# A change to a kernel

A Trainium2 kernel in raw Bass. Each change is traced through the code before it is run; then its result is given, and at the end why.

## The inputs

From the reference program:

~~~python
kernel_name = 'mk_cond_seq_d4_seqx_r8_96ba7b'
~~~

The reference program's inputs, by name, type and shape:

~~~text
x: float32 [16, 128, 128]
itok_B_0_7: int32 [16]
itok_B_6_14: int32 [16]
condB_theta: float32 [16]
condB_phi: float32 [16]
itok_B_0_15: int32 [16]
L0_cond_Wi: float32 [8, 128, 512]
L0_cond_bi: float32 [8, 512]
L0_cond_Wo: float32 [8, 512, 128]
L0_cond_bo: float32 [8, 128]
L0_cond_gamma: float32 [8, 128]
L0_cond_beta: float32 [8, 128]
L1_cond_ln_g: float32 [128]
L1_cond_ln_b: float32 [128]
L1_cond_subj_emb: float32 [32, 64]
L1_cond_hyp_w1: float32 [64, 128]
L1_cond_hyp_b1: float32 [128]
L1_cond_hyp_w2: float32 [128, 128]
L1_cond_hyp_b2: float32 [128]
L1_cond_sty_w1: float32 [128, 64]
L1_cond_sty_b1: float32 [64]
L1_cond_sty_w2: float32 [64, 256]
L1_cond_sty_b2: float32 [256]
L1_cond_router_w: float32 [128, 8]
L1_cond_exp_w1: float32 [8, 128, 512]
L1_cond_exp_b1: float32 [8, 512]
L1_cond_exp_w2: float32 [8, 512, 128]
L1_cond_exp_b2: float32 [8, 128]
L3_cond_down_W: float32 [32, 128]
L3_cond_down_b: float32 [32]
L3_cond_up_W: float32 [128, 32]
L3_cond_up_b: float32 [128]
L3_cond_expert_W: float32 [16, 32, 32]
L3_cond_expert_b: float32 [16, 32]
L3_cond_domain_emb: float32 [16, 32]
L3_cond_ln_gamma: float32 [128]
L3_cond_ln_beta: float32 [128]
~~~

## The kernel

This version passes the check below. Parts that the changes do not touch are left out, as marked.

~~~python
from contextlib import ExitStack
import concourse.bass as bass
from concourse import mybir
F32 = mybir.dt.float32
BF16 = mybir.dt.bfloat16
I32 = mybir.dt.int32
U32 = mybir.dt.uint32
ALU = mybir.AluOpType
ACT = mybir.ActivationFunctionType
AX = mybir.AxisListType
P = 128
ROUND = 12582912.0
TWO_PI_HI = 6.28125
TWO_PI_LO = 0.0019353071795864769
PI = 3.1415925
def small_layout(sizes):
    at, cols = {}, 0
    for name, width in sizes:
        at[name] = (cols, width)
        cols += width
    return at, cols
def conditional_layers_kernel(nc, x, ids3, l0_wi, l0_wo, l0_rows, small_in, exp_w1, exp_w2, exp_b2,
                              l3_w, l3_rows, out, small_sizes, subjects):
    NB, S, D = x.shape
    E0, _, FF = l0_wi.shape
    E1 = exp_w1.shape[0]
    at, small_cols = small_layout(small_sizes)
    NS = subjects
    SE, SH, SM = (at[name][1] for name in ("emb", "hyp_w1", "sty_w1"))
    E3, A, _ = l3_w.shape
    FC = FF // P
    GS = 4
    NG = NB // GS
    GW = GS * D
    TOPK = 2
    HALVES = 2
    HB = NB // HALVES
    HG = NG // HALVES
    KT = TOPK * HB
    BL = (TOPK * HB * S + E1 * (P - 1)) // P
    NBLK = HALVES * BL
    MT = E3 + 2
    W0_SLOTS = 6
    RING, YRING, TRING, WRING = 5, 4, 3, 3
    WARM_START, WARM_ROUTE, WARM_BLOCKS, WARM_L3 = 1, 0, 0, 0
    UNITS = [(GS * g, GS) for g in range(HG)] + [(b, 2) for b in range(GS * HG, NB, 2)]
    NU = len(UNITS)
    assert S == P and D == P and GW == 512 and FC * P == 512
    h_dram = [nc.dram_tensor(f"h_rows{h}", (HB * P, D), F32, kind="Internal").ap() for h in range(HALVES)]
    y_dram = [nc.dram_tensor(f"slot_rows{h}", (BL * P, D), F32, kind="Internal").ap() for h in range(HALVES)]
    with ExitStack() as ctx:
        def sb(name, shape, dt=F32):
            return ctx.enter_context(nc.sbuf_tensor(name, shape, dt))
        def sem(name):
            return ctx.enter_context(nc.semaphore(name))
        bank = [ctx.enter_context(nc.psum_tensor(f"bank{i}", [P, 512], F32)) for i in range(8)]
        ident = sb("ident", [P, P])
        behind = sb("behind", [P, P], BF16)
        ones_bf = sb("ones_bf", [P, P], BF16)
        ones_row = sb("ones_row", [1, MT])
        warm = sb("warm", [1, MT])
        minus_half = sb("minus_half", [P, GS])
        col_i = sb("col_i", [P, P], I32)
        col_f = sb("col_f", [P, P])
        col_bf = sb("col_bf", [P, P], BF16)
        part_i = sb("part_i", [P, 1], I32)
        part_f = sb("part_f", [P, 1])
        scan_mask = sb("scan_mask", [P, E1, HB])
        ids = sb("ids", [NS, 3, NB], I32)
        ids_f = sb("ids_f", [NS, 3, NB])
        pick_l0 = sb("pick_l0", [E0, NB])
# ... lines 72 to 82 left out
        S_SIGN = col["sign"]
# ... lines 84 to 149 left out
        src_p = sb("src_p", [P, BL])
        src_i = sb("src_i", [P, NBLK], I32)
        exp_cmp = sb("exp_cmp", [1, BL, E1])
        exp_f = sb("exp_f", [1, BL])
        exp_i = sb("exp_i", [1, NBLK], I32)
        soft = sb("soft", [P, NB, 8])
        soft_in = sb("soft_in", [P, NB, 8])
        soft_s = sb("soft_s", [P, 4, NB])
        gates = sb("gates", [P, TOPK, NB])
        w1 = sb("w1", [P, E1, FF])
        w2 = sb("w2", [P, E1, FC, D])
        b2_tab = sb("b2_tab", [P, E1, D])
        got = sb("got", [P, RING, D])
        gotT = sb("gotT", [P, TRING, P])
        w1_now = sb("w1_now", [P, WRING, FF])
        hid = sb("hid", [P, 2, FC, P])
        y_blk = sb("y_blk", [P, YRING, D])
        dwT = part("down_T", P)
        dwT_sw = part("down_T_swapped", P)
# ... lines 169 to 185 left out
        nmr3 = sb("nmr3", [P, 2 * GS])
        assert NG * TOPK * GS * D <= 2 * W0_SLOTS * FF
        y_in = w0_place[:, 0:NG * TOPK * GS * D].rearrange("p (g k t d) -> p g k t d", g=NG, k=TOPK, t=GS)
        rot = x_sb
# ... lines 190 to 194 left out
        place = lambda u: UNITS[u][0] % (2 * GS)
        unit = lambda u: range(UNITS[u][1])
        there = lambda u: slice(place(u), place(u) + UNITS[u][1])
        wide = lambda u: slice(place(u) * P, (place(u) + UNITS[u][1]) * P)
        earlier = lambda u: next(v for v in range(u - 1, -1, -1)
                                 if place(v) <= place(u) < place(v) + UNITS[v][1]) if UNITS[u][0] >= 2 * GS else None
        samples_to = lambda u: sum(n for _, n in UNITS[:u + 1])
        l_ids = sem("l_ids")
        l_x = [sem(f"l_x{g}") for g in range(NG)]
        l_bo = sem("l_bo")
        l_w0 = [sem(f"l_w0_{s}") for s in range(W0_SLOTS)]
        l_rows0 = [sem(f"l_rows0_{g}") for g in range(NG)]
        l_small = sem("l_small")
        l_rows3 = sem("l_rows3")
        l_w1 = sem("l_w1")
        l_w3 = sem("l_w3")
        l_m3 = sem("l_m3")
        l_y = [sem(f"l_y{u}") for u in range(NU)]
        st_h = [sem(f"st_h{g}") for g in range(NG)]
        st_y = [sem(f"st_y{i}") for i in range(YRING)]
        gat = [sem(f"gat{i}") for i in range(RING)]
        s_out = [sem(f"s_out{u}") for u in range(NU)]
        k_pool = sem("k_pool")
        k_dve = sem("k_dve")
# ... lines 219 to 221 left out
        v_ids = sem("v_ids")
        v_midx = sem("v_midx")
        p_pro = sem("p_pro")
        v_pro = sem("v_pro")
# ... lines 226 to 228 left out
        a_trig = sem("a_trig")
        v_rot = sem("v_rot")
        p_xT = sem("p_xT")
        a_xT = sem("a_xT")
# ... lines 233 to 259 left out
        v_slot = sem("v_slot")
        v_exp = sem("v_exp")
        p_m3 = sem("p_m3")
        a_m3 = sem("a_m3")
        v_smax = sem("v_smax")
        a_sexp = sem("a_sexp")
        v_gate = sem("v_gate")
        p_gT = sem("p_gT")
        a_gT = sem("a_gT")
        v_w1 = sem("v_w1")
        p_u = sem("p_u")
        a_hid = sem("a_hid")
        p_y = sem("p_y")
        v_y = sem("v_y")
        v_u3 = sem("v_u3")
        p_uT = sem("p_uT")
        a_uT = sem("a_uT")
        p_dn3 = sem("p_dn3")
        a_gelu3 = sem("a_gelu3")
# ... lines 279 to 285 left out
        class Chain:
            def __init__(self, eng, s):
                self.eng, self.s, self.n = eng, s, 0
            def do(self, ins):
                self.n += 1
                return ins.then_inc(self.s, 1)
            def settle(self):
                self.eng.wait_ge(self.s, self.n)
            def wait_for(self, count):
                self.eng.wait_ge(self.s, count)
# ... lines 296 to 298 left out
        up_bank = lambda i: bank[1 + i % 2]
# ... lines 300 to 302 left out
        RANK = HB * E1
# ... lines 304 to 317 left out
        def _(sp):
            sp.dma_start(ids[:].rearrange("p k b -> p (k b)"), row(ids3).to_broadcast([NS, 3 * NB])).then_inc(l_ids, 16)
            sp.wait_ge(l_ids, 16)
            for b in range(NB):
                e = sp.value_load(ids[0:1, 0, b:b + 1], min_val=0, max_val=E0 - 1)
                slot_ = b % W0_SLOTS
                if b >= W0_SLOTS:
                    sp.wait_ge(p_down, b - W0_SLOTS + 1)
                sp.dma_start(wi[:, slot_, :], l0_wi[bass.ds(e, 1)].rearrange("o h i -> h (o i)"))\
                    .then_inc(l_w0[slot_], 16)
                sp.dma_start(wo[:, slot_, :, :], l0_wo[bass.ds(e, 1)].rearrange("o (c p) h -> p (o c) h", p=P))\
                    .then_inc(l_w0[slot_], 16)
                sp.dma_start(rows0[:, b].rearrange("p i d -> p (i d)"),
                             l0_rows[bass.ds(e, 1), 1:3].rearrange("o i d -> o (i d)").to_broadcast([P, 2 * D]))\
                    .then_inc(l_rows0[b // GS], 16)
                if b == W0_SLOTS - 1:
                    sp.dma_start(w3[:], l3_w.rearrange("e o a -> o e a")).then_inc(l_w3, 16)
            for i in range(E1):
                sp.dma_start(w1[:, i, :], exp_w1[i]).then_inc(l_w1, 16)
                sp.dma_start(w2[:, i], exp_w2[i].rearrange("(c p) d -> p c d", p=P)).then_inc(l_w1, 16)
            sp.dma_start(b2_tab[:], exp_b2.rearrange("(o e) d -> o e d", o=1).to_broadcast([P, E1, D]))\
                .then_inc(l_w1, 16)
            sp.wait_ge(v_bias, 1)
            sp.dma_start(m3[A:A + 1, :, :], bias3[:]).then_inc(l_m3, 16)
            for n in range(NBLK):
                sp.wait_ge(v_y, n + 1)
                m = n % BL
                sp.dma_start(y_dram[n // BL][m * P:(m + 1) * P], y_blk[:, n % YRING, :]).then_inc(st_y[n % YRING], 16)
            for u in range(NU):
                b, n = UNITS[u]
                sp.wait_ge(v_o3, u + 1)
                sp.dma_start(out[b:b + n].rearrange("b s d -> s b d"), o3[:, there(u), :]).then_inc(s_out[u], 16)
            for u in range(NU):
                sp.wait_ge(s_out[u], 16)
        @block.gpsimd
        def _(pool):
            g_ = nc.gpsimd
            ch = Chain(pool, gc)
            g_.memset(ones_row[:], 1.0).then_inc(k_pool, 1)
            g_.memset(ident[:], 0.0).then_inc(k_pool, 1)
            g_.iota(col_i[:], [[1, P]], base=0, channel_multiplier=0).then_inc(k_pool, 1)
            g_.iota(part_i[:], [[0, 1]], base=0, channel_multiplier=1).then_inc(k_pool, 1)
            pool.wait_ge(k_pool, 4)
            g_.affine_select(out=ident[:], in_=ident[:], compare_op=ALU.not_equal, fill=1.0, base=0,
                             pattern=[[-1, P]], channel_multiplier=1).then_inc(k_pool, 1)
            g_.memset(minus_half[:], -0.5).then_inc(k_pool, 1)
            g_.memset(ones_bf[:], 1.0).then_inc(k_pool, 1)
            g_.memset(behind[:], -1.0).then_inc(k_pool, 1)
            g_.memset(scan_mask[:], 1.0).then_inc(k_pool, 1)
            g_.memset(a3[:], 1.0).then_inc(k_pool, 1)
            pool.wait_ge(k_pool, 10)
            g_.affine_select(out=behind[:], in_=behind[:], compare_op=ALU.is_ge, fill=0.0, base=0,
                             pattern=[[-1, P]], channel_multiplier=1).then_inc(k_pool, 1)
            g_.memset(scan_mask[:, :, 0:1], 0.0).then_inc(k_pool, 1)
            over_tokens = lambda v: v.rearrange("p (b o) -> p b o", o=1).to_broadcast([P, GS, P])
            def add_bo(g):
                pool.wait_ge(a_xT, g + 1)
                if g == 0:
                    pool.wait_ge(v_pro, 1)
                if g >= 2:
                    pool.wait_ge(p_sum, g - 1)
                g_.tensor_tensor(xbT[:, g % 2].rearrange("p (b s) -> p b s", b=GS),
                                 xT[:, g % 2].rearrange("p (b s) -> p b s", b=GS),
                                 over_tokens(bo_cols[:, GS * g:GS * (g + 1)]), ALU.add).then_inc(g_xbo, 1)
            def power(kind, g):
                pool.wait_ge(v_var[kind], g + 1)
                g_.tensor_tensor(rstd[:, kind, g % 2, :], veps[:, kind, g % 2, :], minus_half[:], ALU.pow)\
                    .then_inc(g_rstd[kind], 1)
            def scale_shift(g):
                pool.wait_ge(v_l0, g + 1)
                bs = slice(GS * g, GS * (g + 1))
                ch.do(g_.tensor_tensor(zg[:, g % 2], z0[:, g % 2], rows0[:, bs, 0, :], ALU.mult))
                ch.settle()
                g_.tensor_tensor(x1[:, bs, :], zg[:, g % 2], rows0[:, bs, 1, :], ALU.add).then_inc(g_x1, 1)
            def hot_tiles(h):
                pool.wait_ge(v_tmp, h + 1)
                if h > 0:
                    pool.wait_ge(p_inv, h)
                g_.tensor_tensor(hot_blk[:, :, 1, :].rearrange("p (k t) n -> p k t n", k=TOPK),
                                 hot_tmp[:].rearrange("p (k t) n -> p k t n", k=TOPK),
                                 col_bf[:, 0:HB].rearrange("p (o t q) -> p o t q", o=1, q=1)
                                 .to_broadcast([P, TOPK, HB, BL]), ALU.mult).then_inc(g_hot, 1)
            def gather(n):
                if n >= RING:
                    pool.wait_ge(p_gT, n - RING + 1)
                g_.indirect_dma_start(got[:, n % RING, :], None, h_dram[n // BL],
                                      bass.IndirectOffsetOnAxis(ap=src_i[:, n:n + 1], axis=0))\
                    .then_inc(gat[n % RING], 16)
            def stored(h):
                pool.wait_ge(v_slot, h + 1)
                for i in range(YRING):
                    pool.wait_ge(st_y[i], 16 * len(range(i, (h + 1) * BL, YRING)))
            def fetch_row(u, t, k):
                h, j = t // HB, k * HB + t % HB
                g_.indirect_dma_start(y_in[:, t // GS, k, t % GS, :], None, y_dram[h],
                                      bass.IndirectOffsetOnAxis(ap=slot_i[:, h, j:j + 1], axis=0))\
                    .then_inc(l_y[u], 16)
            def rows_of(u):
                return [(u, t, k) for t in range(UNITS[u][0], UNITS[u][0] + UNITS[u][1]) for k in range(TOPK)]
            def fetch(u):
                for row_ in rows_of(u):
                    fetch_row(*row_)
            def power3(u):
                pool.wait_ge(v_var3, u + 1)
                g_.tensor_tensor(rs3[:, there(u)], ve3[:, there(u)], minus_half[:, 0:UNITS[u][1]], ALU.pow)\
                    .then_inc(g_rstd3, 1)
            add_bo(0)
# ... lines 425 to 437 left out
            scale_shift(2)
            hot_tiles(0)
            pool.wait_ge(v_idx, 1)
            pool.wait_ge(st_h[0], 16)
            pool.wait_ge(st_h[1], 16)
            for n in range(BL):
                gather(n)
                if n == 1:
                    power(0, 3)
                if n == 4:
                    power(1, 2)
                if n == 6:
                    power(1, 3)
                if n == 10:
                    power(2, 2)
                if n == 12:
                    power(2, 3)
            hot_tiles(1)
            pool.wait_ge(v_idx, 2)
            pool.wait_ge(st_h[2], 16)
            pool.wait_ge(st_h[3], 16)
            for n in range(BL, BL + RING):
                gather(n)
            stored(0)
            first_half = rows_of(0) + rows_of(1)
            for n in range(BL + RING, NBLK):
                gather(n)
                if n - BL - RING < len(first_half):
                    fetch_row(*first_half[n - BL - RING])
            power3(0)
            power3(1)
            stored(1)
            fetch(2)
            for u in range(3, NU):
                fetch(u)
            for u in range(2, NU):
                power3(u)
        @block.scalar
        def _(act):
            a_ = nc.scalar
            def load_x(g):
                act.dma_start(x_sb[:, GS * g:GS * (g + 1), :],
                              x[GS * g:GS * (g + 1)].rearrange("b s d -> s b d")).then_inc(l_x[g], 16)
            def evac_xT(g):
                act.wait_ge(p_xT, g + 1)
                if g >= 2:
                    act.wait_ge(p_up, GS * (g - 1))
                    act.wait_ge(g_xbo, g - 1)
                a_.activation(xT[:, g % 2, :], x_bank[:], ACT.Copy).then_inc(a_xT, 1)
            def film_h(g, first=0, past=GS):
                if first == 0:
                    act.wait_ge(v_film, g + 1)
                    if g >= 2:
                        act.wait_ge(p_rt, g - 1)
                for k in range(first, past):
                    a_.activation(hT[:, g % 2, k * P:(k + 1) * P], z_bank(g)[:, k * P:(k + 1) * P],
                                  ACT.Identity, bias=film[:, g % 2, 1, k:k + 1],
                                  scale=film[:, g % 2, 0, k:k + 1]).then_inc(a_hT, 1)
# ... lines 496 to 504 left out
            def expert0(b):
                return act.value_load(ids[0:1, 0, b:b + 1], min_val=0, max_val=E0 - 1)
# ... lines 507 to 548 left out
            def hot_rows(h):
                act.wait_ge(v_tmp, h + 1)
                if h > 0:
                    act.wait_ge(p_inv, h)
                a_.activation(hot_blk[:, :, 0, :], hot_tmp[:], ACT.Identity, scale=part_f[:, 0:1]).then_inc(a_hot, 1)
# ... lines 554 to 563 left out
            def transposed(n):
                act.wait_ge(p_gT, n + 1)
                if n >= TRING:
                    act.wait_ge(p_u, n - TRING + 1)
                a_.activation(gotT[:, n % TRING, :], got_bank(n), ACT.Copy).then_inc(a_gT, 1)
            def block_expert(n):
                return act.value_load(exp_i[0:1, n:n + 1], min_val=0, max_val=E1 - 1)
            def hidden(n, e):
                act.wait_ge(p_u, n + 1)
                if n >= 2:
                    act.wait_ge(p_y, n - 1)
                for c in range(FC):
                    last = a_.activation(hid[:, n % 2, c, :], up_bank(n)[:, c * P:(c + 1) * P], ACT.Relu,
                                         bias=cols[:, bass.ds(e * FC + (R_B1 + c), 1)])
                last.then_inc(a_hid, 1)
            def evac_uT(u):
                act.wait_ge(p_uT, u + 1)
                if earlier(u) is not None:
                    act.wait_ge(p_res3, earlier(u) + 1)
                a_.activation(uT[:, wide(u)], uT_bank[u][:, 0:UNITS[u][1] * P], ACT.Copy).then_inc(a_uT, 1)
            def gelu3(u):
                act.wait_ge(p_dn3, u + 1)
                if earlier(u) is not None:
                    act.wait_ge(p_up3, earlier(u) + 1)
                a_.activation(a3[0:A, wide(u)], dn3_bank[u][0:A, 0:UNITS[u][1] * P], ACT.Gelu,
                              bias=cols[0:A, R_DB:R_DB + 1]).then_inc(a_gelu3, 1)
            def norm3(u):
                act.wait_ge(v_nmr3, u + 1)
                if earlier(u) is not None:
                    act.wait_ge(v_o3, earlier(u) + 1)
                for k in unit(u):
                    i = place(u) + k
                    last = a_.activation(z3[:, i, :], o3_bank[u][:, k * P:(k + 1) * P], ACT.Identity,
                                         bias=nmr3[:, i:i + 1], scale=rs3[:, i:i + 1])
                last.then_inc(a_z3, 1)
            act.wait_ge(v_exp, 1)
            transposed(0)
            transposed(1)
            e = block_expert(0)
            for k in range(NBLK):
                hidden(k, e)
                if k + 1 == BL:
                    act.wait_ge(v_exp, 2)
                if k + 1 < NBLK:
                    e = block_expert(k + 1)
                if k + 2 < NBLK:
                    transposed(k + 2)
                if k == 7:
# ... lines 612 to 619 left out
                if k == 11:
                    store_rows(3)
                if k == 15:
                    hot_rows(1)
                if k == 14:
                    act.wait_ge(v_smax, 1)
                    a_.activation(soft[:], soft_in[:], ACT.Exp).then_inc(a_sexp, 1)
                if k == 17:
                    a_.activation(warm[:], ones_row[:], ACT.Gelu).then_inc(ac, 1)
                if k == 35:
                    evac_uT(0)
                if k == 36:
                    gelu3(0)
                if k == 43:
                    evac_uT(1)
                if k == 44:
                    gelu3(1)
                if k == 45:
                    norm3(0)
            norm3(1)
            for u in range(2, NU):
                evac_uT(u)
                gelu3(u)
            for u in range(2, NU):
                norm3(u)
        @block.tensor
        def _(pe):
            t_ = nc.tensor
            def mm(out_, lhsT, rhs, start=True, stop=True):
                return t_.matmul(out_, lhsT, rhs, start=start, stop=stop)
            def keep_warm(n, place, rhs):
                for _ in range(n):
                    mm(place[:, 0:rhs.shape[1]], ident[:], rhs).then_inc(p_warm, 1)
            def x_transposes(g):
                pe.wait_ge(l_x[g], 16)
                if g >= 1:
                    pe.wait_ge(a_xT, g)
                for k in range(GS):
                    last = t_.transpose(x_bank[:, k * P:(k + 1) * P], x_sb[:, GS * g + k, :], ident[:])
                last.then_inc(p_xT, 1)
# ... lines 660 to 725 left out
            def rank(h):
                pe.wait_ge(v_top, HG * (h + 1))
                flat = both[h][:].rearrange("p e t -> p (e t)")
                mm(rank_in, behind[:], flat)
                mm(rank_all, ones_bf[:], flat).then_inc(p_rank, 1)
            def inverse(h):
                pe.wait_ge(g_hot, h + 1)
                pe.wait_ge(a_hot, h + 1)
                for j in range(KT):
                    if j % 4 == 0:
                        pe.wait_ge(v_hot, 4 * h + j // 4 + 1)
                    last = mm(inv_bank[:, 0:2 * BL], hot_in[:, j, :],
                              hot_blk[:, j].rearrange("p a n -> p (a n)"), start=(j == 0), stop=(j == KT - 1))
                last.then_inc(p_inv, 1)
# ... lines 740 to 769 left out
                if e == 0:
                    pe.wait_ge(a_hT, 2 * GS)
                if e == GS:
                    pe.wait_ge(a_gelu, NB)
                if e == 3 * GS:
                    pe.wait_ge(a_hrow, 2)
                last = mm(m3_bank[e // GS][0:A, (e % GS) * D:(e % GS + 1) * D], w3[:, e, :], uwT)
                if e % GS == GS - 1:
                    last.then_inc(p_m3, 1)
            pe.wait_ge(l_w1, 16 * (2 * E1 + 1))
            pe.wait_ge(a_m3, 3)
            keep_warm(WARM_ROUTE, up_bank(0), w1[:, 0, :])
            pe.wait_ge(v_bias, 1)
            inverse(0)
            def rows_T(n):
                pe.wait_ge(gat[n % RING], 16 * (n // RING + 1))
                if n >= 4:
                    pe.wait_ge(v_y, n - 3)
                t_.transpose(got_bank(n), got[:, n % RING, :], ident[:]).then_inc(p_gT, 1)
            def blk_up(n):
                pe.wait_ge(a_gT, n + 1)
                pe.wait_ge(v_w1, n + 1)
                if n >= 2:
                    pe.wait_ge(a_hid, n - 1)
                for c in range(FC):
                    last = mm(up_bank(n)[:, c * P:(c + 1) * P], w1_now[:, n % WRING, c * P:(c + 1) * P],
                              gotT[:, n % TRING, :])
                last.then_inc(p_u, 1)
            def blk_down(n, e):
                pe.wait_ge(a_hid, n + 1)
                pe.wait_ge(a_gT, min(n + 3, NBLK))
                if n >= NBLK - 2:
                    pe.wait_ge(v_y, n - 1)
                for c in range(FC):
                    last = mm(y_bank(n), hid[:, n % 2, c, :],
                              w2[:, bass.ds(e, 1), c, :].rearrange("p o d -> p (o d)"),
                              start=(c == 0), stop=(c == FC - 1))
                last.then_inc(p_y, 1)
            def l3_T(u):
                for v in used_by(uT_bank, u):
                    pe.wait_ge(a_uT, v + 1)
                for k in unit(u):
                    pe.wait_ge(v_u3, UNITS[u][0] + k + 1)
                    last = t_.transpose(uT_bank[u][:, k * P:(k + 1) * P], u_b[:, place(u) + k, :], ident[:])
                last.then_inc(p_uT, 1)
            def l3_down(u):
                pe.wait_ge(a_uT, u + 1)
                for v in used_by(dn3_bank, u):
                    pe.wait_ge(a_gelu3, v + 1)
                for k in unit(u):
                    i = place(u) + k
                    last = mm(dn3_bank[u][0:A, k * P:(k + 1) * P], dw_rot[:, UNITS[u][0] + k, :],
                              uT[:, i * P:(i + 1) * P])
                last.then_inc(p_dn3, 1)
            def l3_residual(u):
                for v in used_by(o3_bank, u):
                    pe.wait_ge(a_z3, v + 1)
                for k in unit(u):
                    i = place(u) + k
                    last = mm(o3_bank[u][:, k * P:(k + 1) * P], uT[:, i * P:(i + 1) * P], rot[:, UNITS[u][0] + k, :],
                              start=(k == 0), stop=False)
                last.then_inc(p_res3, 1)
            def l3_up(u):
                b, n = UNITS[u]
                pe.wait_ge(a_gelu3, u + 1)
                for k in unit(u):
                    i = place(u) + k
                    e = pe.value_load(m_idx[0:1, b + k:b + k + 1], min_val=0, max_val=MT - 1)
                    last = mm(o3_bank[u][:, k * P:(k + 1) * P], a3[:, i * P:(i + 1) * P],
                              m3[:, bass.ds(e, 1), :].rearrange("p o d -> p (o d)"), start=False, stop=(k == n - 1))
                last.then_inc(p_up3, 1)
            pe.wait_ge(v_exp, 1)
            pe.wait_ge(a_m3, 5)
            keep_warm(WARM_BLOCKS, up_bank(0), w1[:, 0, :])
            pe.wait_ge(v_l0, NG)
            rows_T(0)
            rows_T(1)
            for k in range(NBLK + 1):
                if k == BL + 1:
                    pe.wait_ge(v_exp, 2)
                if k >= 1:
                    e = pe.value_load(exp_i[0:1, k - 1:k], min_val=0, max_val=E1 - 1)
                if k < NBLK:
                    blk_up(k)
                if k >= 1:
                    blk_down(k - 1, e)
                if k + 2 < NBLK:
                    rows_T(k + 2)
                if k == 3:
                    z_transposes(2)
                if k == 5:
                    z_transposes(3)
                if k == 9:
                    route(2)
                if k == 11:
                    route(3)
                if k == 13:
                    rank(1)
                if k == 18:
                    inverse(1)
                if k == 35:
                    pe.wait_ge(l_m3, 16)
                    pe.wait_ge(v_rot, 1)
                    pe.wait_ge(v_midx, 1)
                    l3_T(0)
                if k == 36:
                    l3_down(0)
                    l3_residual(0)
                if k == 37:
                    l3_up(0)
                if k == 43:
                    l3_T(1)
                if k == 44:
                    l3_down(1)
                    l3_residual(1)
                if k == 45:
                    l3_up(1)
            for u in range(2, NU):
                l3_T(u)
                l3_down(u)
                l3_residual(u)
                l3_up(u)
        @block.vector
        def _(dve):
            v_ = nc.vector
            ch = Chain(dve, vc)
            do, settle = ch.do, ch.settle
            dve.wait_ge(k_pool, 5)
            v_.tensor_copy(col_f[:], col_i[:]).then_inc(k_dve, 1)
# ... lines 899 to 921 left out
            settle()
            v_.tensor_tensor(m_idx[:], clip, gap, ALU.add).then_inc(v_midx, 1)
            dve.wait_ge(p_pro, 1)
            do(v_.tensor_copy(bo_cols[:], q_bo))
# ... lines 926 to 963 left out
            def film_gain():
                dve.wait_ge(a_soft, 1)
                do(v_.tensor_tensor(film_g[:], g_pos[:], g_ln[:], ALU.add))
                settle()
            def stats(kind, g, src):
                before = ch.n
                for k in range(GS):
                    do(v_.bn_stats(st[:, kind, g % 2, k, :], src(k)))
                for k in range(GS):
                    ch.wait_for(before + k + 1)
                    do(v_.bn_aggr(mv[:, kind, g % 2, k, :], st[:, kind, g % 2, k, :]))
                settle()
            def l0_stats(g):
                dve.wait_ge(p_sum, g + 1)
                stats(0, g, lambda k: down_bank(g)[:, k * P:(k + 1) * P])
                v_.tensor_scalar(veps[:, 0, g % 2, :], mv[:, 0, g % 2, :, 1], 1e-12, None, ALU.add)\
                    .then_inc(v_var[0], 1)
# ... lines 981 to 989 left out
            def l0_centre_scale(g):
                dve.wait_ge(l_rows0[g], 16 * GS)
                for k in range(GS):
                    last = v_.scalar_tensor_tensor(
                        out=z0[:, g % 2, k, :], in0=down_bank(g)[:, k * P:(k + 1) * P],
                        scalar=mv[:, 0, g % 2, k, 0:1], in1=rows0[:, GS * g + k, 0, :],
                        op0=ALU.subtract, op1=ALU.mult)
                last.then_inc(v_l0, 1)
            def l0_spread_shift(g):
                dve.wait_ge(g_rstd[0], g + 1)
                dve.wait_ge(v_l0, g + 1)
                for k in range(GS):
                    do(v_.scalar_tensor_tensor(
                        out=x1[:, GS * g + k, :], in0=z0[:, g % 2, k, :], scalar=rstd[:, 0, g % 2, k:k + 1],
                        in1=rows0[:, GS * g + k, 1, :], op0=ALU.mult, op1=ALU.add))
                settle()
            def l1_stats(g):
                if g % 2 == 0:
                    dve.wait_ge(g_x1, g // 2 + 1)
                stats(1, g, lambda k: x1[:, GS * g + k, :])
                v_.tensor_scalar(veps[:, 1, g % 2, :], mv[:, 1, g % 2, :, 1], 1e-5, None, ALU.add)\
                    .then_inc(v_var[1], 1)
            def l1_norm(g):
                dve.wait_ge(g_rstd[1], g + 1)
                if g >= 2:
                    dve.wait_ge(p_zT, g - 1)
                for k in range(GS):
                    v_.tensor_scalar(z1[:, g % 2, k, :], x1[:, GS * g + k, :], mv[:, 1, g % 2, k, 0:1],
                                     rstd[:, 1, g % 2, k:k + 1], ALU.subtract, ALU.mult).then_inc(v_z1, 1)
# ... lines 1019 to 1040 left out
            def top2(g):
# ... lines 1042 to 1046 left out
                for k in range(GS):
                    ch.wait_for(before + k + 1)
                    do(v_.max_index(top_i[:, k, :], top_v[:, GS * g + k, :], logit_bank[:, k * E1:(k + 1) * E1]))
                settle()
# ... lines 1051 to 1072 left out
            def sort_slots(h):
                do(v_.scalar_tensor_tensor(out=pos[:], in0=blk_start[:].rearrange("p (e o) -> p e o", o=1)
                                           .to_broadcast([P, E1, HB]), scalar=float(P), in1=pos[:],
                                           op0=ALU.mult, op1=ALU.add))
                settle()
                do(v_.tensor_tensor(slot_e[:].rearrange("p k e t -> p k (e t)"),
                                    pick[h][:].rearrange("p k e t -> p k (e t)"),
                                    pos[:].rearrange("p (o e) t -> p o (e t)", o=1).to_broadcast([P, TOPK, E1 * HB]),
                                    ALU.mult))
                settle()
                do(v_.tensor_reduce(slot[:].rearrange("p (k t) -> p k t", k=TOPK),
                                    slot_e[:].rearrange("p k e t -> p k t e"), AX.X, ALU.add))
                settle()
                do(v_.tensor_scalar(blk_of[:], slot[:], -(P - 1) / 2, 1.0 / P, ALU.add, ALU.mult))
                settle()
                do(v_.tensor_scalar(blk_of[:], blk_of[:], ROUND, -ROUND, ALU.add, ALU.add))
                settle()
                do(v_.scalar_tensor_tensor(out=in_blk[:], in0=blk_of[:], scalar=-float(P), in1=slot[:],
                                           op0=ALU.mult, op1=ALU.add))
                do(v_.tensor_copy(blk_of_bf[:], blk_of[:]))
                settle()
            def hot_blocks(h):
                if h > 0:
                    dve.wait_ge(p_inv, h)
                    dve.wait_ge(g_hot, h)
                    dve.wait_ge(a_hot, h)
                v_.tensor_tensor(hot_tmp[:], col_bf[:, 0:BL].rearrange("p (o n) -> p o n", o=1)
                                 .to_broadcast([P, KT, BL]),
                                 blk_of_bf[:].rearrange("p (j o) -> p j o", o=1).to_broadcast([P, KT, BL]),
                                 ALU.is_equal).then_inc(v_tmp, 1)
            def hot_slots(first, past):
                for j in range(first, past):
                    last = v_.tensor_scalar(hot_in[:, j, :], col_bf[:], in_blk[:, j:j + 1], None, ALU.is_equal)
                    if j % 4 == 3:
                        last.then_inc(v_hot, 1)
            def block_experts(h):
                v_.tensor_copy(slot_i[:, h, :], slot[:]).then_inc(v_slot, 1)
                do(v_.tensor_tensor(exp_cmp[:], col_f[0:1, 0:BL].rearrange("p (n o) -> p n o", o=1)
                                    .to_broadcast([1, BL, E1]),
                                    blk_end[0:1, :].rearrange("p (o e) -> p o e", o=1).to_broadcast([1, BL, E1]),
                                    ALU.is_ge))
                settle()
                do(v_.tensor_reduce(exp_f[:], exp_cmp[:], AX.X, ALU.add))
                settle()
                v_.tensor_scalar(exp_i[:, h * BL:(h + 1) * BL], exp_f[:], float(E1 - 1), None, ALU.min)\
                    .then_inc(v_exp, 1)
            def sources(h):
                dve.wait_ge(p_inv, h + 1)
                do(v_.tensor_copy(src_p[:], inv_bank[:, 0:BL]))
                settle()
                v_.scalar_tensor_tensor(out=src_i[:, h * BL:(h + 1) * BL], in0=inv_bank[:, BL:2 * BL],
                                        scalar=float(P), in1=src_p[:], op0=ALU.mult, op1=ALU.add).then_inc(v_idx, 1)
# ... lines 1125 to 1150 left out
            def rotations(first, past):
                n = past - first
                do(v_.tensor_tensor(
                    rot[:, first:past, :].rearrange("p b (q j) -> p b q j", j=2),
                    pair_mask[:].rearrange("p (o q r) -> p o q r", o=1, r=1).to_broadcast([P, n, P // 2, 2]),
                    rot_cs[:, :, first:past].rearrange("p j (b o) -> p b o j", o=1).to_broadcast([P, n, P // 2, 2]),
                    ALU.mult))
            def down_rotated(step):
                over_b = lambda t: t.rearrange("p (o a) -> p o a", o=1).to_broadcast([P, NB, A])
                over_a_ = lambda t: t.rearrange("p (b o) -> p b o", o=1).to_broadcast([P, NB, A])
                if step == 0:
                    do(v_.tensor_tensor(dw_rot[:], over_b(dwT), over_a_(trig[:, 1, :]), ALU.mult))
                if step == 1:
                    do(v_.tensor_tensor(dw_tmp[:], over_b(dwT_sw), over_a_(rot_swap[:]), ALU.mult))
                if step == 2:
                    settle()
                    v_.tensor_tensor(dw_rot[:], dw_rot[:], dw_tmp[:], ALU.add).then_inc(v_rot, 1)
            expert = {}
            def stage_w1(n):
                expert[n] = dve.value_load(exp_i[0:1, n:n + 1], min_val=0, max_val=E1 - 1)
                if n >= WRING:
                    dve.wait_ge(p_u, n - WRING + 1)
                v_.tensor_copy(w1_now[:, n % WRING, :],
                               w1[:, bass.ds(expert[n], 1), :].rearrange("p o f -> p (o f)")).then_inc(v_w1, 1)
            def add_b2(n):
                dve.wait_ge(p_y, n + 1)
                if n >= YRING:
                    dve.wait_ge(st_y[n % YRING], 16 * (n // YRING))
                v_.tensor_tensor(y_blk[:, n % YRING, :], y_bank(n),
                                 b2_tab[:, bass.ds(expert.pop(n), 1), :].rearrange("p o d -> p (o d)"), ALU.add)\
                    .then_inc(v_y, 1)
            def combine(u, ks):
                dve.wait_ge(l_y[u], 16 * TOPK * UNITS[u][1])
                before = ch.n
                for k in ks:
                    t = UNITS[u][0] + k
                    do(v_.scalar_tensor_tensor(out=u_a[:, place(u) + k, :], in0=y_in[:, t // GS, 0, t % GS, :],
                                               scalar=gates[:, 0, t:t + 1], in1=x1[:, t, :],
                                               op0=ALU.mult, op1=ALU.add))
                if earlier(u) is not None:
                    dve.wait_ge(p_uT, earlier(u) + 1)
                for i, k in enumerate(ks):
                    ch.wait_for(before + i + 1)
                    t = UNITS[u][0] + k
                    v_.scalar_tensor_tensor(out=u_b[:, place(u) + k, :], in0=y_in[:, t // GS, 1, t % GS, :],
                                            scalar=gates[:, 1, t:t + 1], in1=u_a[:, place(u) + k, :],
                                            op0=ALU.mult, op1=ALU.add).then_inc(v_u3, 1)
            def stats3(u):
                dve.wait_ge(p_up3, u + 1)
                before = ch.n
                for k in unit(u):
                    do(v_.bn_stats(st3[:, place(u) + k, :], o3_bank[u][:, k * P:(k + 1) * P]))
                for k in unit(u):
                    ch.wait_for(before + k + 1)
                    do(v_.bn_aggr(mv3[:, place(u) + k, :], st3[:, place(u) + k, :]))
                settle()
                v_.tensor_scalar(ve3[:, there(u)], mv3[:, there(u), 1], 1e-5, None, ALU.add).then_inc(v_var3, 1)
            def shift_of_norm3(u):
                dve.wait_ge(g_rstd3, u + 1)
                v_.scalar_tensor_tensor(out=nmr3[:, there(u)], in0=mv3[:, there(u), 0], scalar=-1.0,
                                        in1=rs3[:, there(u)], op0=ALU.mult, op1=ALU.mult).then_inc(v_nmr3, 1)
            over_k = lambda v, u: v.rearrange("p (o d) -> p o d", o=1).to_broadcast([P, UNITS[u][1], D])
            def scale_shift3(u):
                dve.wait_ge(a_z3, u + 1)
                do(v_.tensor_tensor(zg3[:, there(u), :], z3[:, there(u), :], over_k(g3, u), ALU.mult))
                settle()
                if earlier(u) is not None:
                    dve.wait_ge(s_out[earlier(u)], 16)
                v_.tensor_tensor(o3[:, there(u), :], zg3[:, there(u), :], over_k(be3, u), ALU.add).then_inc(v_o3, 1)
# ... lines 1220 to 1234 left out
            film_factors(1)
            top2(0)
            dve.wait_ge(p_bias, 1)
            v_.tensor_copy(bias3[:], q_bias3).then_inc(v_bias, 1)
            top2(1)
            count_blocks(0)
            sort_slots(0)
            hot_blocks(0)
            hot_slots(0, KT)
            l0_stats(3)
            sources(0)
            block_experts(0)
            l0_centre_scale(3)
            dve.wait_ge(l_w1, 16 * (2 * E1 + 1))
            dve.wait_ge(v_exp, 1)
            for n in range(WRING - 1):
                stage_w1(n)
            for k in range(NBLK + 1):
                if k + WRING - 1 == BL:
                    dve.wait_ge(v_exp, 2)
                if k + WRING - 1 < NBLK:
                    stage_w1(k + WRING - 1)
                if k >= 1:
                    add_b2(k - 1)
                if k == 0:
                    l1_stats(2)
                    l0_spread_shift(3)
                if k == 1:
                    l1_stats(3)
                if k == 2:
                    l1_norm(2)
                if k == 4:
                    l1_norm(3)
# ... lines 1268 to 1289 left out
                if k == 18:
                    block_experts(1)
                if k == 19:
                    sources(1)
                if k == 21:
                    gate_values()
                if k == 24:
                    rotation_factors()
                if 25 <= k < 29:
                    rotations(4 * (k - 25), 4 * (k - 24))
                if 29 <= k < 32:
                    down_rotated(k - 29)
                if 33 <= k < 35:
                    combine(0, range(2 * (k - 33), 2 * (k - 32)))
                if k == 38:
                    stats3(0)
                if 41 <= k < 43:
                    combine(1, range(2 * (k - 41), 2 * (k - 40)))
                if k == 44:
                    shift_of_norm3(0)
                if k == 46:
                    scale_shift3(0)
            stats3(1)
            shift_of_norm3(1)
            scale_shift3(1)
            combine(2, unit(2))
            combine(3, unit(3))
            stats3(2)
            combine(4, unit(4))
            stats3(3)
            combine(5, unit(5))
            stats3(4)
            shift_of_norm3(2)
            scale_shift3(2)
            shift_of_norm3(3)
            scale_shift3(3)
            stats3(5)
            shift_of_norm3(4)
            scale_shift3(4)
            shift_of_norm3(5)
            scale_shift3(5)
def kernel(**inputs):
    import numpy as _np
# ... lines 1333 to 1337 left out
    def columns(v):
        v = v.reshape(-1, min(v.shape[-1], P))
        return _np.pad(v.T, ((0, P - v.shape[1]), (0, 0)))
    def down(m):
        return _np.pad(m, ((0, P - m.shape[0]), (0, 0)))
    th, ph = a["condB_theta"], a["condB_phi"]
    down_t = a["L3_cond_down_W"].T
    swapped = down_t.reshape(d // 2, 2, -1)[:, ::-1].reshape(d, -1)
    small = [
        ("angle", _np.tile(_np.stack([th, th, ph, ph]), (d // 4, 1))),
        ("sign", _np.tile(_np.array([[-1.0], [1.0]], _np.float32), (d // 2, 1))),
# ... lines 1349 to 1384 left out
    for name, v in laid_out:
        v = _np.ascontiguousarray(v)
        arrays[f"in_{name}"] = v
        args.append(nc.dram_tensor(f"in_{name}", v.shape, _mybir.dt.from_np(v.dtype), kind="ExternalInput").ap())
    args.append(nc.dram_tensor("out_dram", a["x"].shape, _mybir.dt.float32, kind="ExternalOutput").ap())
# ... lines 1390 to 1394 left out
~~~

## The check

Each version is built for the chip and then run in the instruction-level simulator with its race detector on. The run must end, and the outputs must be finite and agree with the reference within bounds. A version can fail by a data race, a semaphore race, a deadlock, NaN or inf, wrong values, a read of memory that it has not written, or a refusal by the build. The simulator fills memory that was never written with NaN and refuses most reads of bytes that still belong to an earlier tile.

## Change 1, to the kernel above

~~~diff
--- before.py
+++ after.py
@@ -41,8 +41,8 @@
     NBLK = HALVES * BL
     MT = E3 + 2
     W0_SLOTS = 6
-    RING, YRING, TRING, WRING = 5, 4, 3, 3
-    WARM_START, WARM_ROUTE, WARM_BLOCKS, WARM_L3 = 1, 0, 0, 0
+    RING, YRING, TRING, WRING = 16, 4, 3, 6
+    WARM_START = 1
     UNITS = [(GS * g, GS) for g in range(HG)] + [(b, 2) for b in range(GS * HG, NB, 2)]
     NU = len(UNITS)
     assert S == P and D == P and GW == 512 and FC * P == 512
@@ -59,6 +59,7 @@
         ones_bf = sb("ones_bf", [P, P], BF16)
         ones_row = sb("ones_row", [1, MT])
         warm = sb("warm", [1, MT])
+        rest = sb("rest", [1, 256])
         minus_half = sb("minus_half", [P, GS])
         col_i = sb("col_i", [P, P], I32)
         col_f = sb("col_f", [P, P])
@@ -156,7 +157,6 @@
         soft_in = sb("soft_in", [P, NB, 8])
         soft_s = sb("soft_s", [P, 4, NB])
         gates = sb("gates", [P, TOPK, NB])
-        w1 = sb("w1", [P, E1, FF])
         w2 = sb("w2", [P, E1, FC, D])
         b2_tab = sb("b2_tab", [P, E1, D])
         got = sb("got", [P, RING, D])
@@ -206,7 +206,8 @@
         l_rows0 = [sem(f"l_rows0_{g}") for g in range(NG)]
         l_small = sem("l_small")
         l_rows3 = sem("l_rows3")
-        l_w1 = sem("l_w1")
+        l_w2 = sem("l_w2")
+        l_w1 = [sem(f"l_w1_{i}") for i in range(WRING)]
         l_w3 = sem("l_w3")
         l_m3 = sem("l_m3")
         l_y = [sem(f"l_y{u}") for u in range(NU)]
@@ -266,7 +267,6 @@
         v_gate = sem("v_gate")
         p_gT = sem("p_gT")
         a_gT = sem("a_gT")
-        v_w1 = sem("v_w1")
         p_u = sem("p_u")
         a_hid = sem("a_hid")
         p_y = sem("p_y")
@@ -333,16 +333,32 @@
                 if b == W0_SLOTS - 1:
                     sp.dma_start(w3[:], l3_w.rearrange("e o a -> o e a")).then_inc(l_w3, 16)
             for i in range(E1):
-                sp.dma_start(w1[:, i, :], exp_w1[i]).then_inc(l_w1, 16)
-                sp.dma_start(w2[:, i], exp_w2[i].rearrange("(c p) d -> p c d", p=P)).then_inc(l_w1, 16)
+                sp.dma_start(w2[:, i], exp_w2[i].rearrange("(c p) d -> p c d", p=P)).then_inc(l_w2, 16)
             sp.dma_start(b2_tab[:], exp_b2.rearrange("(o e) d -> o e d", o=1).to_broadcast([P, E1, D]))\
-                .then_inc(l_w1, 16)
+                .then_inc(l_w2, 16)
             sp.wait_ge(v_bias, 1)
             sp.dma_start(m3[A:A + 1, :, :], bias3[:]).then_inc(l_m3, 16)
-            for n in range(NBLK):
+            def load_w1(n):
+                e = sp.value_load(exp_i[0:1, n:n + 1], min_val=0, max_val=E1 - 1)
+                if n >= WRING:
+                    sp.wait_ge(p_u, n - WRING + 1)
+                sp.dma_start(w1_now[:, n % WRING, :], exp_w1[bass.ds(e, 1)].rearrange("o d f -> d (o f)"))\
+                    .then_inc(l_w1[n % WRING], 16)
+            def store_y(n):
                 sp.wait_ge(v_y, n + 1)
                 m = n % BL
                 sp.dma_start(y_dram[n // BL][m * P:(m + 1) * P], y_blk[:, n % YRING, :]).then_inc(st_y[n % YRING], 16)
+            sp.wait_ge(v_exp, 1)
+            for n in range(WRING - 1):
+                load_w1(n)
+            for k in range(NBLK):
+                if k + WRING - 1 == BL:
+                    sp.wait_ge(v_exp, 2)
+                if k >= 1:
+                    store_y(k - 1)
+                if k + WRING - 1 < NBLK:
+                    load_w1(k + WRING - 1)
+            store_y(NBLK - 1)
             for u in range(NU):
                 b, n = UNITS[u]
                 sp.wait_ge(v_o3, u + 1)
@@ -403,6 +419,11 @@
                 g_.indirect_dma_start(got[:, n % RING, :], None, h_dram[n // BL],
                                       bass.IndirectOffsetOnAxis(ap=src_i[:, n:n + 1], axis=0))\
                     .then_inc(gat[n % RING], 16)
+                if n % BL >= 2:
+                    pause()
+            def pause():
+                ch.do(g_.memset(rest[:], 0.0))
+                ch.settle()
             def stored(h):
                 pool.wait_ge(v_slot, h + 1)
                 for i in range(YRING):
@@ -448,29 +469,28 @@
                     power(1, 2)
                 if n == 6:
                     power(1, 3)
-                if n == 10:
+                if n == 9:
                     power(2, 2)
-                if n == 12:
+                if n == 11:
                     power(2, 3)
-            hot_tiles(1)
+                if n == 17:
+                    hot_tiles(1)
             pool.wait_ge(v_idx, 2)
             pool.wait_ge(st_h[2], 16)
             pool.wait_ge(st_h[3], 16)
-            for n in range(BL, BL + RING):
+            for n in range(BL, NBLK):
                 gather(n)
             stored(0)
-            first_half = rows_of(0) + rows_of(1)
-            for n in range(BL + RING, NBLK):
-                gather(n)
-                if n - BL - RING < len(first_half):
-                    fetch_row(*first_half[n - BL - RING])
-            power3(0)
-            power3(1)
+            for u in range(2):
+                for row_ in rows_of(u):
+                    fetch_row(*row_)
+                    pause()
             stored(1)
             fetch(2)
+            power3(0)
             for u in range(3, NU):
                 fetch(u)
-            for u in range(2, NU):
+            for u in range(1, NU):
                 power3(u)
         @block.scalar
         def _(act):
@@ -626,21 +646,12 @@
                     a_.activation(soft[:], soft_in[:], ACT.Exp).then_inc(a_sexp, 1)
                 if k == 17:
                     a_.activation(warm[:], ones_row[:], ACT.Gelu).then_inc(ac, 1)
-                if k == 35:
-                    evac_uT(0)
-                if k == 36:
-                    gelu3(0)
-                if k == 43:
-                    evac_uT(1)
-                if k == 44:
-                    gelu3(1)
-                if k == 45:
-                    norm3(0)
-            norm3(1)
-            for u in range(2, NU):
+            for u in range(NU):
                 evac_uT(u)
                 gelu3(u)
-            for u in range(2, NU):
+                if u == 1:
+                    norm3(0)
+            for u in range(1, NU):
                 norm3(u)
         @block.tensor
         def _(pe):
@@ -776,9 +787,8 @@
                 last = mm(m3_bank[e // GS][0:A, (e % GS) * D:(e % GS + 1) * D], w3[:, e, :], uwT)
                 if e % GS == GS - 1:
                     last.then_inc(p_m3, 1)
-            pe.wait_ge(l_w1, 16 * (2 * E1 + 1))
+            pe.wait_ge(l_w2, 16 * (E1 + 1))
             pe.wait_ge(a_m3, 3)
-            keep_warm(WARM_ROUTE, up_bank(0), w1[:, 0, :])
             pe.wait_ge(v_bias, 1)
             inverse(0)
             def rows_T(n):
@@ -788,7 +798,7 @@
                 t_.transpose(got_bank(n), got[:, n % RING, :], ident[:]).then_inc(p_gT, 1)
             def blk_up(n):
                 pe.wait_ge(a_gT, n + 1)
-                pe.wait_ge(v_w1, n + 1)
+                pe.wait_ge(l_w1[n % WRING], 16 * (n // WRING + 1))
                 if n >= 2:
                     pe.wait_ge(a_hid, n - 1)
                 for c in range(FC):
@@ -840,7 +850,6 @@
                 last.then_inc(p_up3, 1)
             pe.wait_ge(v_exp, 1)
             pe.wait_ge(a_m3, 5)
-            keep_warm(WARM_BLOCKS, up_bank(0), w1[:, 0, :])
             pe.wait_ge(v_l0, NG)
             rows_T(0)
             rows_T(1)
@@ -867,24 +876,10 @@
                     rank(1)
                 if k == 18:
                     inverse(1)
-                if k == 35:
-                    pe.wait_ge(l_m3, 16)
-                    pe.wait_ge(v_rot, 1)
-                    pe.wait_ge(v_midx, 1)
-                    l3_T(0)
-                if k == 36:
-                    l3_down(0)
-                    l3_residual(0)
-                if k == 37:
-                    l3_up(0)
-                if k == 43:
-                    l3_T(1)
-                if k == 44:
-                    l3_down(1)
-                    l3_residual(1)
-                if k == 45:
-                    l3_up(1)
-            for u in range(2, NU):
+            pe.wait_ge(l_m3, 16)
+            pe.wait_ge(v_rot, 1)
+            pe.wait_ge(v_midx, 1)
+            for u in range(NU):
                 l3_T(u)
                 l3_down(u)
                 l3_residual(u)
@@ -1165,19 +1160,12 @@
                 if step == 2:
                     settle()
                     v_.tensor_tensor(dw_rot[:], dw_rot[:], dw_tmp[:], ALU.add).then_inc(v_rot, 1)
-            expert = {}
-            def stage_w1(n):
-                expert[n] = dve.value_load(exp_i[0:1, n:n + 1], min_val=0, max_val=E1 - 1)
-                if n >= WRING:
-                    dve.wait_ge(p_u, n - WRING + 1)
-                v_.tensor_copy(w1_now[:, n % WRING, :],
-                               w1[:, bass.ds(expert[n], 1), :].rearrange("p o f -> p (o f)")).then_inc(v_w1, 1)
-            def add_b2(n):
+            def add_b2(n, e):
                 dve.wait_ge(p_y, n + 1)
                 if n >= YRING:
                     dve.wait_ge(st_y[n % YRING], 16 * (n // YRING))
                 v_.tensor_tensor(y_blk[:, n % YRING, :], y_bank(n),
-                                 b2_tab[:, bass.ds(expert.pop(n), 1), :].rearrange("p o d -> p (o d)"), ALU.add)\
+                                 b2_tab[:, bass.ds(e, 1), :].rearrange("p o d -> p (o d)"), ALU.add)\
                     .then_inc(v_y, 1)
             def combine(u, ks):
                 dve.wait_ge(l_y[u], 16 * TOPK * UNITS[u][1])
@@ -1241,21 +1229,22 @@
             sort_slots(0)
             hot_blocks(0)
             hot_slots(0, KT)
+            block_experts(0)
+            sources(0)
             l0_stats(3)
-            sources(0)
-            block_experts(0)
             l0_centre_scale(3)
-            dve.wait_ge(l_w1, 16 * (2 * E1 + 1))
+            dve.wait_ge(l_w2, 16 * (E1 + 1))
             dve.wait_ge(v_exp, 1)
-            for n in range(WRING - 1):
-                stage_w1(n)
+            def b2_of(n):
+                return dve.value_load(exp_i[0:1, n:n + 1], min_val=0, max_val=E1 - 1)
+            e = b2_of(0)
             for k in range(NBLK + 1):
-                if k + WRING - 1 == BL:
-                    dve.wait_ge(v_exp, 2)
-                if k + WRING - 1 < NBLK:
-                    stage_w1(k + WRING - 1)
                 if k >= 1:
-                    add_b2(k - 1)
+                    add_b2(k - 1, e)
+                    if k == BL:
+                        dve.wait_ge(v_exp, 2)
+                    if k < NBLK:
+                        e = b2_of(k)
                 if k == 0:
                     l1_stats(2)
                     l0_spread_shift(3)
@@ -1299,25 +1288,20 @@
                     rotations(4 * (k - 25), 4 * (k - 24))
                 if 29 <= k < 32:
                     down_rotated(k - 29)
-                if 33 <= k < 35:
-                    combine(0, range(2 * (k - 33), 2 * (k - 32)))
-                if k == 38:
-                    stats3(0)
-                if 41 <= k < 43:
-                    combine(1, range(2 * (k - 41), 2 * (k - 40)))
-                if k == 44:
-                    shift_of_norm3(0)
-                if k == 46:
-                    scale_shift3(0)
+            combine(0, unit(0))
+            stats3(0)
+            combine(1, unit(1))
+            shift_of_norm3(0)
+            scale_shift3(0)
             stats3(1)
-            shift_of_norm3(1)
-            scale_shift3(1)
             combine(2, unit(2))
             combine(3, unit(3))
             stats3(2)
             combine(4, unit(4))
             stats3(3)
             combine(5, unit(5))
+            shift_of_norm3(1)
+            scale_shift3(1)
             stats3(4)
             shift_of_norm3(2)
             scale_shift3(2)
~~~

### Trace

1. The diff, hunk by hunk.
- Constants: RING 5→16 (`got`, `gat`), WRING 3→6 (`w1_now`); WARM_ROUTE, WARM_BLOCKS and WARM_L3 are dropped.
- Buffers: `rest` [1,256] is added, `w1` removed.
- Semaphores: `l_w1` becomes six, `l_w2` is new, `v_w1` goes.
- Sync: per-block `load_w1` is interleaved with `store_y`.
- Pool: `pause()` follows gathers; power(2,·) moves to n=9 and 11; `hot_tiles(1)` to n=17; fetches follow all gathers; power3 is reordered.
- Scalar: unit work moves behind the block loop; norm3(1) comes after gelu3(5).
- Tensor: waits on `l_w2` and `l_w1[n % WRING]`; all six units follow the loop.
- Vector: `stage_w1` is removed, `b2_of` added, `block_experts(0)`/`sources(0)` precede `l0_stats(3)`; the unit tail is reordered.

2. Sizes. `rotations(4 * (k - 25), ...)` for four k gives NB=16, so HB=8, NG=4, HG=2. UNITS = (0,4),(4,4),(8,2),(10,2),(12,2),(14,2), NU=6. Old steps up to k=46 fit NBLK=46, BL=23, E1=8: (2048+1016)//128 = 23. FF=512.

3. Space. Per partition `w1` frees 8·512·4 = 16384 B. `got` adds 11·512 = 5632, `w1_now` 3·2048 = 6144, `rest` 1024. The sum falls by 3584 B. Semaphores grow by 16 (gat +11, l_w2 +1, l_w1 +5, v_w1 −1). The printed names stay well under the 256 that the Trainium skill gives.

4. w1 streaming. load_w1(0..4) follow `sp.wait_ge(v_exp, 1)`, so exp_i columns 0..22 exist. At k=0 load 5 goes to slot 5. At k=1, load 6 into slot 0 waits p_u≥1, meaning blk_up(0) has read the slot. blk_up(6) waits `l_w1[0]` at 32. Can two loads share one count? Load 6 waits on p_u 1, and blk_up(0) had already waited for 16, so only one load per slot is in flight. The skill warns about exactly that sharing; here it cannot occur. Last load: 45, slot 3, waits p_u 40, and PE waits 16·8 for slot 3 (loads 3, 9, ..., 45: eight). The source view is [128,512], matching the slot.

5. Does SP block in a cycle? At k=18 it waits v_exp 2 before store_y(17) and load 23. Vector reaches block_experts(1) at its k=18 after add_b2(17). That needs p_y 18, w1 blocks ≤18 (SP has issued up to 22), and st_y[1] at 64: stores 1, 5, 9, 13, all issued by SP k=14. No cycle.

6. b2 expert. `e = b2_of(0)` follows v_exp≥1. At k=23 vector waits v_exp 2, which its own k=18 raised. add_b2(k-1, e) takes the e loaded the trip before: k=1 uses block 0, k=46 uses block 45. Correct pairing.

7. Gathers. gather(16) waits p_gT≥1, freeing slot 0; gather(45) waits p_gT 30. rows_T(n) waits `16 * (n // RING + 1)`; n=45 gives 48 on gat[13] (13, 29, 45). Each reissue follows the transpose that waited for the previous one. `pause()` uses `ch` with do and settle, so writes to `rest` are ordered. A [1,256] memset is legal for Pool.

8. Could hot_tiles(1) at n=17 deadlock? It waits v_tmp 2, raised by hot_blocks(1) in unprinted vector lines. The old ACT order bounds its place: hot_rows(1) at ACT k=15 also waits v_tmp 2, after hidden(15) and transposed(17). At vector k=17, hot_blocks would need p_y 17, so hidden(16), which the old ACT order puts behind that wait. It is therefore at vector k≤16, which needs blk_down(15) and a_gT 18, so gather 17. Gather 17 is issued before hot_tiles(1). inverse(1) at PE k=18 follows rows_T(20), which Pool reaches once hot_tiles(1) is done. This one closes.

9. power(2,2) at n=9 holds gathers to 0..9, so the v_var[2]=3 producer must lie at vector k≤8 (k needs gather k+1). The old place allowed k≤9. row_stats and its call are left out. z_transposes(2) is at PE k=3 and l1_norm(2) at vector k=2, so there is room for it, and nothing printed puts it at 9. The n=11 case likewise moves the bound to k≤10. A residual doubt remains.

10. block_experts(0) and sources(0) before l0_stats(3). block_experts reads `slot` and `blk_end`, settled in sort_slots. sources waits p_inv 1; inverse(0) waits l_w2 144, v_bias, g_hot, a_hot, v_hot, and a_m3, partly unprinted. hot_tiles(0) sits behind scale_shift(2), which asks v_l0≥3, not 4. PE's `v_l0, NG` wait stands after inverse(0). No printed line before inverse(0) needs l0_stats(3), and l0_centre_scale(3) was already behind sources.

11. Moved fetches. stored(0) waits the same counts; each st_y slot has one store in flight because add_b2 waits for its predecessor. `l_y[u]` collects all 8 or 4 rows and combine waits for the full sum. stored(1) needs v_slot 2 and all stores, none of which depends on unit work, so power3(0) behind it cannot cycle.

12. Unit tail, dependencies. Vector: combine0, stats0, combine1, shift0, scale0. scale0 needs norm3(0), after gelu3(1); PE runs l3_T(1) on combine1's v_u3. Then stats1, combine2, combine3, stats2 (p_up3 3 needs only gelu3(2)), combine4, stats3, combine5, shift1. norm3(1) follows gelu3(5), whose p_dn3 6 needs combine5: already done. power3(1) needs v_var3 2: done. norm3(2..5) then match vector's order.

13. Reuse in the tail. power3(2) overwrites rs3 0:2 after v_var3 3, raised after scale0's a_z3 wait. power3(4) overwrites rs3 4:6 after stats3(4), which stands behind scale_shift3(1) and its `a_z3, 2`. nmr3 and mv3 follow the same order. ve3 4:6 is rewritten after shift1's `g_rstd3, 2`.

14. PSUM in the tail. l3_T(0) waits v_u3 1, which follows add_b2(45), so the loop banks are drained. The removed in-loop waits l_m3, v_rot, v_midx reappear before the units. l3_residual(u) waits `a_z3, v + 1` for sharers. If units 2–4 shared unit 1's bank, that would need norm3(1) before ACT leaves evac/gelu: a deadlock. The o3_bank map is unprinted; sharing by unit 5 alone, or with unit 0, is harmless.

15. Leftovers. No printed line uses `w1`, `v_w1` or the dropped WARM names. The waits for `l_w1` at 2·E1+1 became `l_w2` at E1+1 = 8 w2 loads plus b2_tab.

16. Weighing. No printed line fails. The riskiest new access is the DMA into `w1_now`, closed by `sp.wait_ge(p_u, n - WRING + 1)` and PE's `l_w1` wait. The remaining risk is a deadlock through the unprinted bank map or row_stats placement. The forecast is a pass.

Verdict before the run: it passes the check (chance of passing: 77 in 100).

### Result

The version passed the check. It also gave the right result on a Trainium2 chip.

## Why change 1 passed

A near version deadlocked:

~~~text
DeadlockException: Deadlock detected!
simulate(): machine quiescent with 26 timeline(s) still parked — deadlock:
  core 0 I-1207: parked on SemWait { wait: SyncWait { sync_type: semaphore, id: 234, ant_name: Some("v_o3"), wait_mode: sem_ge_imm, wait_value: Some(1), wait_reg: None }, receive_overhead_ns: 0 }
  core 0 I-1691: parked on SemWait { wait: SyncWait { sync_type: semaphore, id: 230, ant_name: Some("v_var3"), wait_mode: sem_ge_imm, wait_value: Some(2), wait_reg: None }, receive_overhead_ns: 35 }
[cut]
~~~

From that version to this one:

~~~diff
--- before.py
+++ after.py
@@ -650,5 +650,7 @@
                 evac_uT(u)
                 gelu3(u)
-            for u in range(NU):
+                if u == 1:
+                    norm3(0)
+            for u in range(1, NU):
                 norm3(u)
         @block.tensor
~~~

The place easiest to break is the engine order in the unit tail. Vector runs `scale_shift3(0)`, which waits `dve.wait_ge(a_z3, u + 1)`, before `combine(2, unit(2))`. Only norm3(0) on Scalar raises a_z3 to 1. Scalar's `evac_uT(2)` waits p_uT 3, which needs l3_T(2), which needs the v_u3 of combine(2).

So norm3(0) has to come before `evac_uT(2)`. The lines `if u == 1:` and `norm3(0)` put it after gelu3(1), where everything it needs, Pool's power3(0) for `shift_of_norm3(0)` included, comes from work that does not wait for norm3(0).

The near version placed every evac_uT and gelu3 first. By the code, Scalar then stood at `evac_uT(2)`, PE at l3_T(2) and Vector at a_z3 1. The message fits. The wait on v_o3 at 1 is likely SP's first output store, since v_o3 is raised by `scale_shift3(0)`. The wait on v_var3 at 2 is likely Pool's power3(1), since stats3(1) follows that call on Vector. The message as cut prints none of the Scalar, PE and Vector waits.

norm3(1) may stay after the loop, because combine(5) precedes `shift_of_norm3(1)` on Vector. The rule comes from the code: each engine runs its own stream in order, so a wait must not stand ahead of work that its producer needs.

The trace in hindsight. The forecast was right. Step 12 decided it: it ran the tail across Vector, Scalar and PE, with "scale0 needs norm3(0), after gelu3(1)", and showed that norm3(1) can wait for gelu3(5).



Step 9 rested on the left-out row_stats and its call, and step 14 on the left-out o3_bank map. Step 8 inferred the place of hot_blocks(1) from the printed Scalar order. The pass settles that power(2,2) at n=9 and power(2,3) at n=11 do not deadlock, and that no bank sharing among the units blocks l3_residual in this order.

To carry over. When interleaved per-unit work is moved into separate loops on several engines, list for each wait in one engine's tail what the producing engine must pass first, and check that none of it needs work placed after that wait.
